# A change to a kernel

A Trainium2 kernel in Tile for eight cores. Each change is traced through the code before it is run; then its result is given, and at the end why.

## The inputs

From the reference program:

~~~python
kernel_name = 'mk_decoder_preln_d1_seqx_r8_921ffb'
~~~

The reference program's inputs, by name, type and shape, before any split over the cores:

~~~text
x: bfloat16 [16, 256, 128]
ctx_1024: bfloat16 [16, 1601, 128]
L0_attn_Wq: bfloat16 [128, 128]
L0_attn_bq: bfloat16 [128]
L0_attn_Wk: bfloat16 [128, 128]
L0_attn_bk: bfloat16 [128]
L0_attn_Wv: bfloat16 [128, 128]
L0_attn_bv: bfloat16 [128]
L0_attn_Wo: bfloat16 [128, 128]
L0_attn_bo: bfloat16 [128]
L0_xattn_prefix_k: bfloat16 [10, 128]
L0_xattn_prefix_v: bfloat16 [10, 128]
L0_ffn_wg: bfloat16 [64, 128]
L0_ffn_shared_w1: bfloat16 [768, 128]
L0_ffn_shared_w2: bfloat16 [128, 384]
L0_ffn_expert_w1: bfloat16 [64, 768, 128]
L0_ffn_expert_w2: bfloat16 [64, 128, 384]
~~~

## The kernel

This version passes the check below.

~~~python
from contextlib import ExitStack
import numpy as np
import ml_dtypes
from concourse import mybir
import concourse.bass as bass
from concourse.kernels.custom_comms.mesh import (
    tile_mesh_allgather_device,
    tile_mesh_alltoall_device,
)
BF = mybir.dt.bfloat16
F16 = mybir.dt.float16
F32 = mybir.dt.float32
I16 = mybir.dt.int16
I32 = mybir.dt.int32
ALU = mybir.AluOpType
ACT = mybir.ActivationFunctionType
AX = mybir.AxisListType
RG = [list(range(8))]
SHARD = ("core_a", "core_b", "hbm")
CAP = 160
def input_shard_spec():
    return {
        "x": (SHARD, None, None),
        "ctx_1024": (SHARD, None, None),
        "L0_ffn_expert_w1": (SHARD, None, None),
        "L0_ffn_expert_w2": (SHARD, None, None),
    }
def _consts():
    P = np.arange(128)
    ident = np.eye(128)
    upper = (P[:, None] <= P[None, :]).astype(np.float32)
    e, t = P // 32, P % 32
    same = e[:, None] == e[None, :]
    strict = (same & (t[:, None] < t[None, :])).astype(np.float32)
    incl = (same & (t[:, None] <= t[None, :])).astype(np.float32)
    causal = np.where(P[None, :] <= P[:, None], 0.0, -1e30)
    ones = np.ones((128, 128))
    tile128 = (t * 128.0 + 256.0)[:, None]
    cb = np.concatenate([ident, causal, ones, upper, strict, incl, tile128, tile128], 1)
    inv = 1.0 / 10000.0 ** (np.arange(0, 128, 2, dtype=np.float32) / 128)
    fr = np.repeat(np.arange(256, dtype=np.float32)[:, None] * inv[None], 2, -1)
    cos, sin = np.cos(fr).T, np.sin(fr).T
    sin = sin * np.where(P % 2 == 0, -1.0, 1.0)[:, None]
    ch = np.concatenate([cos, sin], 1)
    s = np.tile(P[:, None], (1, 5)).astype(np.float32)
    s[:, 4] = 128 + P % 32
    cf = np.concatenate([s, (e * 160.0)[:, None], (e[:, None] == np.arange(4)[None, :]) * 1.0], 1)
    return cb.astype(ml_dtypes.bfloat16), ch.astype(np.float16), cf.astype(np.float32)
def kernel(tc, ins, outs):
    E = mybir.EngineType
    with tc.manual_schedule(engines={E.DVE, E.PE, E.Activation}):
        _kernel(tc, ins, outs)
def _kernel(tc, ins, outs):
    E = mybir.EngineType
    nc = tc.nc
    out = outs[0]
    g = lambda n: ins["L0_" + n]
    x, ctx = ins["x"], ins["ctx_1024"]
    cb_np, ch_np, cf_np = _consts()
    cb_d = nc.inline_tensor(cb_np, name="cb_const")
    ch_d = nc.inline_tensor(ch_np, name="ch_const")
    cf_d = nc.inline_tensor(cf_np, name="cf_const")
    xall = nc.dram_tensor("xall", [4352, 192], F16)
    nc.scalar.preload_act_table_set("natural_log_exp_and_others")
    pid = nc.vector.partition_id()
    es = ExitStack()
    per = es.enter_context(tc.sbuf_pool(name="per", bufs=1))
    pre_cm = tc.sbuf_pool(name="pre", bufs=1)
    pre = pre_cm.__enter__()
    sp, aq, pq = nc.sync.dma_start, nc.scalar.dma_start, nc.gpsimd.dma_start
    V, S, T = nc.vector, nc.scalar, nc.tensor
    eps = per.tile([128, 1], F32, name="eps")
    scr = per.tile([128, 1], F32, name="scr")
    ident16 = per.tile([128, 128], F16, name="ident16")
    xb = per.tile([128, 2, 2, 128], BF, name="xb")
    ch = per.tile([128, 512], F16, name="ch")
    cb = per.tile([128, cb_np.shape[1]], BF, name="cb")
    cf = per.tile([128, cf_np.shape[1]], F32, name="cf")
    wq = per.tile([128, 4, 128], BF, name="wqkvo")
    wsw = per.tile([128, 2, 128], BF, name="wsw")
    bc = per.tile([128, 8], BF, name="bc")
    bcf = per.tile([128, 4], F32, name="bcf")
    bor = per.tile([1, 128], BF, name="bor")
    zrow = per.tile([1, 192], F16, name="zrow")
    va = [pre.tile([128, 13, 129], BF, name=f"va{b}") for b in range(2)]
    kl = [pre.tile([128, 128], BF, name=f"kl{b}") for b in range(2)]
    wgn = pre.tile([64, 128], BF, name="wgn")
    w1n = per.tile([128, 9, 2, 3, 128], BF, name="w1n")
    w2n = per.tile([128, 9, 384], BF, name="w2n")
    V.memset(eps[:], 1e-5)
    for b in range(2):
        V.memset(va[b][:, :, 128:129], 1.0)
    nc.gpsimd.memset(ident16[:], 0.0)
    nc.gpsimd.affine_select(
        out=ident16[:], in_=ident16[:], compare_op=ALU.not_equal, fill=1.0, base=0, pattern=[[-1, 128]], channel_multiplier=1)
    sp(out=xb[:, 0], in_=x[0, :, :].rearrange("(t p) c -> p t c", p=128))
    aq(out=wq[:, 0, :], in_=g("attn_Wq")[:, :])
    aq(out=wq[:, 1, :], in_=g("attn_Wk")[:, :])
    sp(out=xb[:, 1], in_=x[1, :, :].rearrange("(t p) c -> p t c", p=128))
    col = lambda n: g(n)[:].rearrange("(p o) -> p o", o=1)
    for i, n in enumerate(["attn_bq", "attn_bk"]):
        pq(out=bc[:, i : i + 1], in_=col(n))
        src = g(n)[:].rearrange("(p two) -> two p", two=2)
        dst = bc[:, 2 + i : 3 + i].rearrange("(p two) o -> two p o", two=2)
        for j in range(2):
            pq(out=dst[j], in_=src[1 - j].rearrange("(p o) -> p o", o=1))
    sp(out=ch[:], in_=ch_d[:, :])
    aq(out=wq[:, 2, :], in_=g("attn_Wv")[:, :])
    sp(out=cb[:], in_=cb_d[:, :])
    aq(out=wq[:, 3, :], in_=g("attn_Wo")[:, :])
    pq(out=bc[:, 4:5], in_=col("attn_bv"))
    pq(out=bor[:], in_=g("attn_bo")[:].rearrange("(o p) -> o p", o=1))
    for b in range(2):
        sp(out=va[b][0:65, 12, 0:128], in_=ctx[b, 1536:1601, :])
        sp(out=kl[b][0:65, :], in_=ctx[b, 1536:1601, :])
    for b in range(2):
        sp(out=va[b][:, 0:12, 0:128], in_=ctx[b, 0:1536, :].rearrange("(p j) c -> p j c", j=12))
        pq(out=kl[b][65:75, :], in_=g("xattn_prefix_k")[:, :])
        pq(out=va[b][65:75, 12, 0:128], in_=g("xattn_prefix_v")[:, :])
    sp(out=wgn[:], in_=g("ffn_wg")[:, :])
    sp(out=cf[:], in_=cf_d[:, :])
    sp(out=w1n[:, 8], in_=g("ffn_shared_w1")[:, :].rearrange("(a p f) h -> p a f h", a=2, p=128))
    sp(out=w2n[:, 8], in_=g("ffn_shared_w2")[:, :])
    for e in (0, 2, 4, 6, 1, 3, 5, 7):
        sp(out=w1n[:, e], in_=g("ffn_expert_w1")[e, :, :].rearrange("(a p f) h -> p a f h", a=2, p=128))
        if e == 0:
            sp(out=w2n[:, 0:8], in_=g("ffn_expert_w2")[:, :, :].rearrange("e h f -> h e f"))
    cosT, sinT = ch[:, 0:256], ch[:, 256:512]
    ident, causal, ones, upper, strict, incl = (cb[:, i * 128 : i * 128 + 128] for i in range(6))
    tile128 = cb[:, 768:770]
    s_k = lambda k: cf[:, k : k + 1]
    off160 = cf[:, 5:6]
    sel4 = cf[:, 6:10]
    M = per.tile([128, 2, 129], BF, name="M")
    iota_t = per.tile([128, 4096], I16, name="iota_t")
    iota_j = per.tile([128, 640], I16, name="iota_j")
    nc.gpsimd.memset(zrow[:], 0.0)
    pq(out=xall[128:129, :], in_=zrow[:])
    ps1_cm = tc.psum_pool(name="ps1", bufs=1)
    ps = ps1_cm.__enter__()
    NB = dict(S=3, B=2, C=1, T=2)
    def bk(tag, shape, dt=F32, name="bk"):
        return ps.tile(shape, dt, name=name, tag=tag, bufs=NB[tag])
    class Norm:
        def __init__(self, src, dst, name):
            n = len(src)
            self.src, self.dst, self.n = src, dst, n
            self.st = per.tile([128, n, 6], F32, name=name + "st")
            self.mv = per.tile([128, n, 2], F32, name=name + "mv")
            self.rs = per.tile([128, 2, n], F32, name=name + "rs")
        def stats(self, t):
            V.bn_stats(self.st[:, t, :], self.src[t])
            V.bn_aggr(self.mv[:, t, :], self.st[:, t, :])
        def rstd(self):
            S.activation(self.rs[:, 0, :], self.mv[:, :, 1], ACT.Ln, bias=eps[:])
            S.activation(self.rs[:, 1, :], self.rs[:, 0, :], ACT.Exp, scale=-0.5)
        def apply(self, t):
            V.tensor_scalar(
                out=self.dst[t], in0=self.src[t], scalar1=self.mv[:, t, 0:1], scalar2=self.rs[:, 1, t : t + 1],
                op0=ALU.subtract, op1=ALU.mult)
        def front(self):
            for t in range(self.n):
                V.bn_stats(self.st[:, t, :], self.src[t])
            for t in range(self.n):
                V.bn_aggr(self.mv[:, t, :], self.st[:, t, :])
            self.rstd()
        def back(self):
            for t in range(self.n):
                self.apply(t)
    kT = [pre.tile([128, 13 * 128], BF, name=f"kT{b}") for b in range(2)]
    wT = per.tile([128, 81 * 128], BF, name="wT")
    eidx = [8, 0, 2, 4, 6, 1, 3, 5, 7]
    w1T = lambda e, i: wT[:, (eidx.index(e) * 9 + i) * 128 : (eidx.index(e) * 9 + i + 1) * 128]
    w2T = lambda e, f: w1T(e, 6 + f)
    blocks = []
    for b in range(2):
        for j in range(13):
            if j < 12:
                blocks.append((kT[b], j * 128, va[b][:, j, 0:128], 128))
            else:
                blocks.append((kT[b], j * 128, kl[b][0:75, :], 75))
    for n, e in enumerate(eidx):
        for i in range(9):
            src = w1n[:, e, i // 3, i % 3, :] if i < 6 else w2n[:, e, :].rearrange("h (p f) -> h f p", f=3)[:, i - 6, :]
            blocks.append((wT, (n * 9 + i) * 128, src, 128))
    units = []
    for bl in blocks:
        if units and units[-1][0][0] is bl[0] and len(units[-1]) < 8:
            units[-1].append(bl)
        else:
            units.append([bl])
    pend = []
    def flush(eng):
        if pend:
            dst, o, w, tp = pend.pop()
            if eng is S:
                S.copy(dst[:, o : o + w], tp[:, 0:w])
            else:
                V.tensor_copy(dst[:, o : o + w], tp[:, 0:w])
    def fill(engs, alloc=None):
        for c in engs:
            flush(S if c == "S" else V)
            if units:
                u = units.pop(0)
                tp = alloc("U", [128, 1024], BF, "tp") if alloc else bk("T", [128, 1024], BF, "tp")
                w = 0
                for dst, o, src, kk in u:
                    T.transpose(tp[:, w : w + kk], src, ident[0:kk, 0:kk])
                    w += kk
                pend.append((u[0][0], u[0][1], w, tp))
    B2 = range(2)
    h1 = pre.tile([128, 4, 128], F16, name="h1")
    l1 = [Norm([xb[:, b, t, :] for t in B2], [h1[:, 2 * b + t, :] for t in B2], f"l1{b}") for b in B2]
    for b in B2:
        l1[b].front()
    d, s = (v.rearrange("p i (c two) -> p i c two", two=2) for v in (wsw[:], wq[:, 0:2, :]))
    S.copy(d[:, :, :, 0], s[:, :, :, 1])
    S.copy(d[:, :, :, 1], s[:, :, :, 0])
    for b in B2:
        l1[b].back()
    V.tensor_copy(bcf[:], bc[:, 0:4])
    hT = pre.tile([128, 512], F16, name="hT")
    for b in B2:
        hp = bk("CB"[b], [128, 256], F16, "hp")
        for t in B2:
            T.transpose(hp[:, t * 128 : (t + 1) * 128], h1[:, 2 * b + t, :], ident16[:])
        S.copy(hT[:, b * 256 : b * 256 + 256], hp[:])
    scale = 1.0 / float(np.sqrt(np.float32(128.0)))
    ra = [pre.tile([128, 2, 256], F16, name=f"ra{b}") for b in B2]
    rb = [pre.tile([128, 2, 256], F16, name=f"rb{b}") for b in B2]
    v = pre.tile([128, 4, 128], F16, name="v")
    pqu, pqs = {}, {}
    def rope_pe(b):
        o = slice(b * 256, b * 256 + 256)
        pqu[b], pqs[b] = bk("S", [128, 2, 256], F32, "pqu"), bk("SB"[b], [128, 2, 256], F32, "pqs")
        for dst, w in ((pqs[b], wsw), (pqu[b], wq)):
            for i in B2:
                T.matmul(dst[:, i, :], w[:, i, :], hT[:, o], start=True, stop=True)
        for i in B2:
            S.activation(ra[b][:, i, :], pqu[b][:, i, :], ACT.Identity, bias=bcf[:, i : i + 1])
    def rope_sin(b, i):
        V.scalar_tensor_tensor(
            out=rb[b][:, i, :], in0=pqs[b][:, i, :], scalar=bcf[:, 2 + i : 3 + i], in1=sinT, op0=ALU.add, op1=ALU.mult)
    def rope_cos(b):
        V.tensor_tensor(out=ra[b][:], in0=ra[b][:], in1=cosT.unsqueeze(1).to_broadcast([128, 2, 256]), op=ALU.mult)
    def rope_add(b):
        V.tensor_tensor(out=ra[b][:], in0=ra[b][:], in1=rb[b][:], op=ALU.add)
    def value():
        pv = bk("T", [128, 4, 128], F32, "pv")
        for t in range(4):
            T.matmul(pv[:, t, :], hT[:, t * 128 : (t + 1) * 128], wq[:, 2, :], start=True, stop=True)
        S.copy(v[:], pv[:])
    rope_pe(0)
    rope_pe(1)
    value()
    nc.gpsimd.tensor_copy(M[:, :, 128], tile128)
    nc.gpsimd.iota(iota_j[:, 0:512], pattern=[[160, 4], [1, 128]], base=0, channel_multiplier=0)
    nc.gpsimd.iota(iota_j[:, 512:640], pattern=[[160, 4], [1, 32]], base=128, channel_multiplier=0)
    for c in range(8):
        nc.gpsimd.iota(iota_t[:, c * 512 : c * 512 + 512], pattern=[[1, 512]], base=256 + c * 512, channel_multiplier=0)
    crow = pre.tile([128, 128], F32, name="crow")
    xc = pre.tile([128, 4, 128], F32, name="xc")
    def const_row():
        cps = bk("C", [128, 128], F32, "cps")
        T.matmul(cps[:], bc[:, 4:5].to_broadcast([128, 128]), wq[:, 3, :], start=True, stop=False)
        T.matmul(cps[:], ones[0:1, :], bor[:], start=False, stop=True)
        S.copy(crow[:], cps[:])
        for t in range(4):
            nc.gpsimd.tensor_tensor(out=xc[:, t, :], in0=xb[:, t // 2, t % 2, :], in1=crow[:], op=ALU.add)
    sums = per.tile([128, 2, 4], F32, name="sums")
    nm = per.tile([128, 2, 4], F32, name="nm")
    pr = [pre.tile([128, 384], F16, name=f"pr{b}") for b in B2]
    pT = [pre.tile([128, 384], F16, name=f"pT{b}") for b in B2]
    oT = [pre.tile([128, 256], F16, name=f"oT{b}") for b in B2]
    x1 = [per.tile([128, 2, 128], F32, name=f"x1_{b}") for b in B2]
    sc = {}
    hq = [pre.tile([128, 2, 128], F16, name=f"hq{b}") for b in B2]
    l2 = [Norm([x1[b][:, t, :] for t in B2], [hq[b][:, t, :] for t in B2], f"l2{b}") for b in B2]
    qT = [pre.tile([128, 256], F16, name=f"qT{b}") for b in B2]
    sls = (slice(0, 128), slice(128, 384))
    def scores(b):
        q, k = ra[b][:, 0, :], ra[b][:, 1, :]
        sc[b] = bk("B", [128, 384], F32, f"sc{b}")
        T.matmul(sc[b][:, 0:128], q[:, 0:128], k[:, 0:128], start=True, stop=False)
        T.matmul(sc[b][:, 0:128], ident, causal, start=False, stop=True)
        T.matmul(sc[b][:, 128:384], q[:, 128:256], k[:], start=True, stop=False)
        T.matmul(sc[b][:, 256:384], ident, causal, start=False, stop=True)
    def soft(b):
        for t, sl in enumerate(sls):
            V.tensor_reduce(out=nm[:, 0, 2 * b + t : 2 * b + t + 1], in_=sc[b][:, sl], axis=AX.X, op=ALU.max)
        V.tensor_scalar(
            out=nm[:, 1, 2 * b : 2 * b + 2], in0=nm[:, 0, 2 * b : 2 * b + 2], scalar1=-scale, scalar2=None, op0=ALU.mult)
        for t, sl in enumerate(sls):
            i = 2 * b + t
            S.activation(
                pr[b][:, sl], sc[b][:, sl], ACT.Exp, bias=nm[:, 1, i : i + 1], scale=scale, accum_out=sums[:, 0, i : i + 1])
    def ptrans(b):
        ptp = bk("S", [128, 384], F16, "ptp")
        for j in range(3):
            T.transpose(ptp[:, j * 128 : (j + 1) * 128], pr[b][:, j * 128 : (j + 1) * 128], ident16[:])
        V.tensor_copy(pT[b][:], ptp[:])
    def pvmul(b):
        op = bk("S", [128, 256], F32, "op")
        T.matmul(op[:], v[:, 2 * b, :], pT[b][:, 0:256], start=True, stop=False)
        T.matmul(op[:, 128:256], v[:, 2 * b + 1, :], pT[b][:, 256:384], start=False, stop=True)
        S.copy(oT[b][:], op[:])
        V.reciprocal(sums[:, 1, 2 * b : 2 * b + 2], sums[:, 0, 2 * b : 2 * b + 2])
    def oproj(b):
        pw = bk("S", [128, 2, 128], F32, "pw")
        for t in B2:
            T.matmul(pw[:, t, :], oT[b][:, t * 128 : (t + 1) * 128], wq[:, 3, :], start=True, stop=True)
        for t in B2:
            V.scalar_tensor_tensor(
                out=x1[b][:, t, :], in0=pw[:, t, :], scalar=sums[:, 1, 2 * b + t : 2 * b + t + 1], in1=xc[:, 2 * b + t, :],
                op0=ALU.mult, op1=ALU.add)
        l2[b].front()
    def query(b):
        l2[b].back()
        hp = bk("CB"[b], [128, 256], F16, "hp2")
        for t in B2:
            T.transpose(hp[:, t * 128 : (t + 1) * 128], hq[b][:, t, :], ident16[:])
        S.copy(qT[b][:], hp[:])
    rope_sin(0, 0)
    rope_sin(0, 1)
    rope_cos(0)
    rope_add(0)
    scores(0)
    fill("S")
    rope_sin(1, 0)
    rope_sin(1, 1)
    soft(0)
    rope_cos(1)
    rope_add(1)
    fill("S")
    scores(1)
    const_row()
    ptrans(0)
    soft(1)
    pvmul(0)
    ptrans(1)
    fill("S")
    oproj(0)
    pvmul(1)
    fill("S")
    query(0)
    oproj(1)
    fill("S")
    x2 = [per.tile([128, 2, 128], F32, name=f"x2_{b}") for b in B2]
    x2h = [per.tile([128, 2, 128], F16, name=f"x2h_{b}") for b in B2]
    dg = pre.tile([128, 4, 128], BF, name="dg")
    mx = per.tile([128, 4, 5], F32, name="mx")
    rd = per.tile([128, 4], F32, name="rd")
    xp = [pre.tile([128, 13, 128], F16, name=f"xp{u}") for u in range(4)]
    qu = lambda u: qT[u // 2][:, (u % 2) * 128 : (u % 2 + 1) * 128]
    po = {}
    sqt = {}
    def sq_pe(u, c):
        n = min(512, 1611 - c * 512)
        sqt[u, c] = bk("S", [128, 512], F32, "sq")
        T.matmul(sqt[u, c][:, 0:n], qu(u), kT[u // 2][:, c * 512 : c * 512 + n], start=True, stop=True)
    def sq_max(u, c):
        V.reduce_max(mx[:, u, c : c + 1], sqt[u, c][:, 0 : min(512, 1611 - c * 512)], axis=AX.X)
    def sq_end(u):
        V.tensor_reduce(out=mx[:, u, 4:5], in_=mx[:, u, 0:4], axis=AX.X, op=ALU.max, negate=True)
        V.tensor_scalar(out=dg[:, u, :], in0=ident, scalar1=mx[:, u, 4:5], scalar2=None, op0=ALU.mult)
    def sq(u, c):
        sq_pe(u, c)
        sq_max(u, c)
        if c == 3:
            sq_end(u)
    def sT(u, gi):
        j0 = gi * 4
        n = min(4, 13 - j0)
        kk = 128 if gi < 3 else 75
        s_ = bk("B", [128, 4, 128], F32, "sT")
        for j in range(j0, j0 + n):
            T.matmul(s_[0:kk, j - j0, :], kT[u // 2][:, j * 128 : j * 128 + kk], qu(u), start=True, stop=False)
            T.matmul(s_[0:kk, j - j0, :], ones[:, 0:kk], dg[:, u, :], start=False, stop=True)
        S.activation(xp[u][0:kk, j0 : j0 + n, :], s_[0:kk, 0:n, :], ACT.Exp)
    def pvx(u, gi):
        if gi == 0:
            po[u] = bk("C", [128, 129], F32, "po")
        j0 = gi * 4
        for j in range(j0, min(j0 + 4, 13)):
            kk = 128 if j < 12 else 75
            T.matmul(po[u][:], xp[u][0:kk, j, :], va[u // 2][0:kk, j, :], start=(j == 0), stop=(j == 12))
    def x2u(u):
        b, t = u // 2, u % 2
        V.reciprocal(rd[:, u : u + 1], po[u][:, 128:129])
        V.scalar_tensor_tensor(
            out=x2[b][:, t, :], in0=po[u][:, 0:128], scalar=rd[:, u : u + 1], in1=x1[b][:, t, :], op0=ALU.mult, op1=ALU.add)
    xs = per.tile([128, 4, 192], F16, name="xs")
    hT3 = per.tile([128, 512], F16, name="hT3")
    mk = per.tile([128, 4, 64], BF, name="mk")
    wgT = per.tile([128, 64], BF, name="wgT")
    x2T = per.tile([128, 512], F16, name="x2T")
    m8 = per.tile([128, 4, 8], F32, name="m8")
    nmx = per.tile([128, 4], F32, name="nmx")
    rep = per.tile([128, 4, 64], F32, name="rep")
    ex = per.tile([128, 4, 64], F32, name="ex")
    e8 = per.tile([128, 4, 8], F32, name="e8")
    den = per.tile([128, 2, 4], F32, name="den")
    l3 = [Norm([x2[b][:, t, :] for t in B2], [xs[:, 2 * b + t, 0:128] for t in B2], f"l3{b}") for b in B2]
    lp = {}
    def gate_pe(b):
        hp = bk("S", [128, 256], F16, "hp3")
        for t in B2:
            T.transpose(hp[:, t * 128 : (t + 1) * 128], xs[:, 2 * b + t, 0:128], ident16[:])
        S.copy(hT3[:, b * 256 : b * 256 + 256], hp[:])
    def gate_lp(b):
        lp[b] = bk("S", [128, 2, 64], F32, "lp")
        for t in B2:
            o = b * 256 + t * 128
            T.matmul(lp[b][:, t, :], hT3[:, o : o + 128], wgT[:], start=True, stop=True)
    def top8(b):
        r = slice(2 * b, 2 * b + 2)
        for t in B2:
            V.max(m8[:, 2 * b + t, :], lp[b][:, t, :])
        for t in B2:
            V.match_replace(rep[:, 2 * b + t, :], m8[:, 2 * b + t, :], lp[b][:, t, :], -3.0e38)
        V.tensor_tensor(out=mk[:, r, :], in0=rep[:, r, :], in1=lp[b][:], op=ALU.is_lt)
        V.tensor_scalar(out=nmx[:, r], in0=m8[:, r, 0], scalar1=-1.0, scalar2=None, op0=ALU.mult)
    def gexp(b):
        for t in B2:
            i = 2 * b + t
            S.activation(e8[:, i, :], m8[:, i, :], ACT.Exp, bias=nmx[:, i : i + 1], accum_out=den[:, 0, i : i + 1])
            S.activation(ex[:, i, :], lp[b][:, t, :], ACT.Exp, bias=nmx[:, i : i + 1])
    def gw(b):
        r = slice(2 * b, 2 * b + 2)
        V.tensor_scalar(out=den[:, 0, r], in0=den[:, 0, r], scalar1=1.1920929e-07, scalar2=None, op0=ALU.max)
        V.reciprocal(den[:, 1, r], den[:, 0, r])
        V.tensor_tensor(out=ex[:, r, :], in0=ex[:, r, :], in1=mk[:, r, :], op=ALU.mult)
        V.tensor_tensor(
            out=xs[:, r, 128:192], in0=ex[:, r, :], in1=den[:, 1, r].unsqueeze(2).to_broadcast([128, 2, 64]), op=ALU.mult)
    xv = xall[256:4352, :].rearrange("(r b t p) c -> b r t p c", r=8, b=2, t=2)
    def publish(b):
        tile_mesh_allgather_device(
            tc, xv[b], xs[:, 2 * b : 2 * b + 2, :], "R p t c -> S R t p c", replica_groups=RG, stream=f"h{b}")
    for c in range(4):
        sq_pe(0, c)
        sq_max(0, c)
        if c == 1:
            query(1)
    sq_end(0)
    for c in range(4):
        sq(1, c)
    fill("S")
    for gi in range(4):
        sT(0, gi)
        sq(2, gi)
    fill("S")
    for gi in range(4):
        sT(1, gi)
        if gi < 2:
            pvx(0, 2 * gi)
            pvx(0, 2 * gi + 1)
        if gi == 1:
            x2u(0)
        sq(3, gi)
    fill("S")
    tpg = bk("T", [128, 64], BF, "tpg")
    T.transpose(tpg[:], wgn[:], ident[0:64, 0:64])
    for gi in range(4):
        sT(2, gi)
        if gi < 2:
            pvx(1, 2 * gi)
            pvx(1, 2 * gi + 1)
        if gi == 1:
            x2u(1)
            l3[0].stats(0)
            l3[0].stats(1)
    sT(3, 0)
    sT(3, 1)
    for gi in range(4):
        pvx(2, gi)
    S.copy(wgT[:], tpg[:])
    l3[0].rstd()
    sT(3, 2)
    l3[0].back()
    sT(3, 3)
    x2u(2)
    l3[1].stats(0)
    gate_pe(0)
    for gi in range(4):
        pvx(3, gi)
    gate_lp(0)
    fill("S")
    x2u(3)
    l3[1].stats(1)
    l3[1].rstd()
    fill("S")
    top8(0)
    l3[1].back()
    gexp(0)
    gate_pe(1)
    fill("S")
    gw(0)
    publish(0)
    gate_lp(1)
    top8(1)
    snd = per.tile([128, 2, 128], BF, name="snd")
    cp = bk("S", [128, 2, 128], F32, "cp")
    for gg in B2:
        lm = mk[:].rearrange("p t (e g) -> p (t e) g", g=2)[:, :, gg]
        T.matmul(cp[:, gg, :], lm, upper, start=True, stop=True)
    V.tensor_copy(snd[:], cp[:])
    with tc.collective(replica_groups=RG, shared_outs=[M[:]], sems=1, stream="m") as cc:
        (recv,) = cc.sems
        inc = 0
        for gg in B2:
            inc += cc.remote_dma_broadcast_einops(
                M[:, gg, 0:128], snd[:, gg, :], remote_sem=recv, rearrange="R (t S e) f -> S (e R t) f", sizes=dict(t=4, e=4))
        cc.wait_inc(recv, inc, acquire=[M[:]])
    gexp(1)
    gw(1)
    publish(1)
    nc.scalar.activation(scr[:], eps[:], ACT.Silu)
    for b in B2:
        nc.gpsimd.tensor_copy(x2h[b][:], x2[b][:])
    fill("SVSS")
    while units or pend:
        fill("S")
    for b in B2:
        xt = bk("C", [128, 256], F16, "xt")
        for t in B2:
            T.transpose(xt[:, t * 128 : (t + 1) * 128], x2h[b][:, t, :], ident16[:])
        S.copy(x2T[:, b * 256 : b * 256 + 256], xt[:])
    ps1_cm.__exit__(None, None, None)
    pre_cm.__exit__(None, None, None)
    ps2 = es.enter_context(tc.psum_pool(name="ps2", bufs=1, reuse_waits="tile"))
    moe = es.enter_context(tc.sbuf_pool(name="moe", bufs=1, reuse_waits="tile"))
    NB2 = dict(Q=4, U=2, X=1, Y=1)
    def b2(tag, shape, dt=F32, name="b2"):
        return ps2.tile(shape, dt, name=name, tag=tag, bufs=NB2[tag])
    gs = moe.tile([128, 3, 512], BF, name="gs")
    rng = moe.tile([128, 2, 2], F32, name="rng")
    H = [moe.tile([128, 2, 640], BF, name=f"H{gg}") for gg in B2]
    idf = moe.tile([128, 10], F32, name="idf")
    idi = moe.tile([128, 10], I32, name="idi")
    wsl = moe.tile([128, 10], F32, name="wsl")
    ST = moe.tile([128, 12, 2, 1024], BF, name="ST")
    xg = moe.tile([128, 10, 192], F16, name="xg")
    XT = [moe.tile([128, 4, 160], F16, name=f"XT{gg}") for gg in B2]
    GT = [moe.tile([128, 3, 4, 160], BF, name=f"GT{gg}") for gg in B2]
    Yw = moe.tile([128, 10, 128], BF, name="Yw")
    sup = {}
    def shared_up(f):
        a, c = b2("U", [128, 512], name="sa"), b2("U", [128, 512], name="sc2")
        T.matmul(c[:], w1T(8, 3 + f), hT3[:], start=True, stop=True)
        T.matmul(a[:], w1T(8, f), hT3[:], start=True, stop=True)
        sl = moe.tile([128, 512], BF, name="sl", bufs=2)
        S.activation(sl[:], c[:], ACT.Silu)
        sup[f] = a, sl
    def shared_mul(f):
        V.tensor_tensor(out=gs[:, f, :], in0=sup[f][0][:], in1=sup[f][1][:], op=ALU.mult)
    bp = b2("Y", [128, 2, 2], name="bp")
    T.matmul(bp[:, 0, :], strict, M[:, :, 127], start=True, stop=True)
    T.matmul(bp[:, 1, :], incl, M[:, :, 127], start=True, stop=True)
    V.tensor_scalar(out=rng[:], in0=bp[:], scalar1=float(CAP), scalar2=off160, op0=ALU.min, op1=ALU.add)
    G = {}
    def masks(gg):
        V.tensor_scalar(out=H[gg][:, 0, :], in0=iota_j[:], scalar1=rng[:, 0, gg : gg + 1], scalar2=None, op0=ALU.is_ge)
        V.tensor_scalar(
            out=H[gg][:, 1, :], in0=iota_j[:], scalar1=rng[:, 1, gg : gg + 1], scalar2=-1.0, op0=ALU.is_ge, op1=ALU.mult)
        V.tensor_scalar(
            out=M[:, gg, 0:128], in0=M[:, gg, 0:128], scalar1=bp[:, 0, gg : gg + 1], scalar2=255.0, op0=ALU.add, op1=ALU.min)
    def gmul(n):
        gg, k = done[n]
        G[n] = b2("Q", [128, 129], name="G")
        for h in B2:
            T.matmul(G[n][:], H[gg][:, h, k * 128 : (k + 1) * 128], M[:, gg, :], start=(h == 0), stop=(h == 1))
    def slots(n):
        gg, k = done[n]
        kk = gg * 5 + k
        jk = moe.tile([128, 128], BF, name="jk", bufs=2)
        V.tensor_scalar(
            out=jk[:], in0=G[n][:, 0:128], scalar1=s_k(k), scalar2=G[n][:, 128:129], op0=ALU.is_le, op1=ALU.add,
            accum_out=idf[:, kk : kk + 1])
        V.tensor_copy(idi[:, kk : kk + 1], idf[:, kk : kk + 1])
        nc.gpsimd.indirect_dma_start(
            xg[:, kk, :], None, xall[:, :], bass.IndirectOffsetOnAxis(ap=idi[:, kk : kk + 1], axis=0))
    stv = iota_t[:].rearrange("p (h c i f) -> p h i c f", h=2, c=4, i=2)
    stx = lambda kk, hi: kk if not hi else 10 + kk // 5
    def onehot(kk, i, hi=0, at=None):
        V.tensor_scalar(
            out=ST[:, stx(kk, hi) if at is None else at, i, :].rearrange("p (c f) -> p c f", c=4), in0=stv[:, hi, i],
            scalar1=idf[:, kk : kk + 1], scalar2=None, op0=ALU.is_equal)
    def weight(n):
        gg, k = done[n]
        kk = gg * 5 + k
        if k < 4:
            V.tensor_copy(wsl[:, kk : kk + 1], xg[:, kk, bass.ds(pid * 8 + (128 + 2 * k + gg), 1)])
        else:
            jw = moe.tile([128, 4], F32, name="jw", bufs=2)
            wv = moe.tile([128, 8], F32, name="wv", bufs=2)
            V.tensor_copy(wv[:], xg[:, kk, bass.ds(pid * 8 + 128, 8)])
            V.scalar_tensor_tensor(
                out=jw[:], in0=wv[:].rearrange("p (k g) -> p k g", g=2)[:, :, gg], scalar=1.0, in1=sel4, op0=ALU.mult, op1=ALU.mult,
                accum_out=wsl[:, kk : kk + 1])
    def xpose(n):
        gg, k = done[n]
        kk = gg * 5 + k
        xq = b2("X", [128, 128], F16, "xq")
        T.transpose(xq[:], xg[:, kk, 0:128], ident16[:])
        if k < 4:
            S.copy(XT[gg][:, k, 0:128], xq[:])
        else:
            S.copy(XT[gg][:, :, 128:160], xq[:].rearrange("p (e s) -> p e s", e=4))
    def up(n):
        gg, k = done[n]
        e = k * 2 + gg
        c, a = b2("U", [128, 3, 160], name="ec"), b2("U", [128, 3, 160], name="ea")
        for f in range(3):
            T.matmul(c[:, f, :], w1T(e, 3 + f), XT[gg][:, k, :], start=True, stop=True)
        for f in range(3):
            T.matmul(a[:, f, :], w1T(e, f), XT[gg][:, k, :], start=True, stop=True)
        sl = moe.tile([128, 3, 160], BF, name="sle", bufs=2)
        S.activation(sl[:], c[:], ACT.Silu)
        V.tensor_tensor(out=GT[gg][:, :, k, :], in0=a[:], in1=sl[:], op=ALU.mult)
    def down(n):
        gg, k = done[n]
        kk = gg * 5 + k
        y = b2("Y", [128, 128], name="y")
        if k < 4:
            for f in range(3):
                T.matmul(y[:], GT[gg][:, f, k, 0:128], w2T(k * 2 + gg, f), start=(f == 0), stop=(f == 2))
        else:
            for kq in range(4):
                for f in range(3):
                    T.matmul(
                        y[32 * kq : 32 * kq + 32, :], GT[gg][:, f, kq, 128:160], w2T(kq * 2 + gg, f),
                        start=(f == 0), stop=(f == 2), tile_position=(0, 32 * kq))
        S.activation(Yw[:, kk, :], y[:], ACT.Copy, scale=wsl[:, kk : kk + 1])
    done = [(0, 4), (0, 0), (0, 1), (0, 2), (0, 3), (1, 4), (1, 0), (1, 1), (1, 2), (1, 3)]
    KK = [gg * 5 + k for gg, k in done]
    accs = {}
    def comb(i, hi, n, start, stop, tag="Q", at=None):
        for h in B2:
            qi = (i, hi, h)
            if start:
                accs[qi] = b2(tag[h % len(tag)], [128, 512], name="acc")
            T.matmul(
                accs[qi][:], Yw[:, KK[n], :], ST[:, stx(KK[n], hi) if at is None else at, i, h * 512 : h * 512 + 512],
                start=start, stop=stop)
    so = [moe.tile([128, 8, 256], BF, name=f"so{i}") for i in B2]
    def evac(i, hi, h, eng):
        dst = so[i][:, 4 * hi + 2 * h : 4 * hi + 2 * h + 2, :].rearrange("p c f -> p (c f)")
        if eng is S:
            S.copy(dst, accs[i, hi, h][:])
        else:
            V.tensor_copy(dst, accs[i, hi, h][:])
    masks(0)
    for n in range(4):
        gmul(n)
    slots(0)
    gmul(4)
    slots(1)
    shared_up(0)
    slots(2)
    masks(1)
    gmul(5)
    gmul(6)
    slots(3)
    gmul(7)
    slots(4)
    shared_mul(0)
    gmul(8)
    slots(5)
    gmul(9)
    shared_up(1)
    slots(6)
    shared_mul(1)
    slots(7)
    slots(8)
    shared_up(2)
    slots(9)
    shared_mul(2)
    fl = moe.tile([128, 2, 4], BF, name="fl")
    fi = moe.tile([1, 9], I32, name="fi")
    V.tensor_scalar(
        out=fl[:], in0=idf[:].rearrange("p (g k) -> p g k", k=5)[:, :, 0:4], scalar1=2303.5, scalar2=None, op0=ALU.is_gt)
    def flags():
        fp_ = b2("Y", [1, 8], name="flp")
        T.matmul(fp_[:], ones[:, 0:1], fl[:].rearrange("p g k -> p (g k)"), start=True, stop=True)
        V.tensor_copy(fi[:, 0:8], fp_[:])
        with nc.allow_low_precision("counts up to 1024"):
            V.tensor_reduce(out=fi[:, 8:9], in_=fp_[:], axis=AX.X, op=ALU.add)
        return nc.values_load(
            fi[0:1, 8:9], engines=[E.PE, E.DVE], min_val=0, max_val=1024, skip_runtime_bounds_check_because="a count")
    order = [1, 2, 3, 4, 0, 6, 7, 8, 9, 5]
    ready, low = [], [[], []]
    def step_down(n):
        weight(n)
        down(n)
        ready.append(n)
    def step_comb(i, n):
        comb(i, 0, n, not low[i], len(low[i]) == 9)
        low[i].append(n)
    xpose(0)
    xpose(1)
    onehot(KK[1], 0)
    up(1)
    xpose(2)
    flag = flags()
    onehot(KK[2], 0)
    up(2)
    xpose(3)
    step_down(1)
    for n in (3, 4, 6, 7, 8, 9):
        onehot(KK[n], 0)
        up(n)
        if n == 4:
            xpose(5)
        if n < 9:
            xpose(6 if n == 4 else n + 1)
        old = list(ready)
        ready.clear()
        for m in old:
            step_comb(0, m)
        if n == 6:
            step_down(4)
            onehot(KK[0], 0)
            step_down(0)
        else:
            step_down(n - 1)
    onehot(KK[5], 0)
    onehot(KK[0], 0, 1)
    onehot(KK[5], 0, 1)
    for m in ready:
        step_comb(0, m)
    ready.clear()
    step_down(9)
    step_down(5)
    comb(0, 1, 0, True, False, "U")
    for n in range(2):
        onehot(KK[order[n]], 1)
        step_comb(1, order[n])
    step_comb(0, 9)
    step_comb(0, 5)
    comb(0, 1, 5, False, True, "U")
    def rare(i):
        with tc.If(flag > 0):
            for n in range(1, 10):
                if n != 5:
                    onehot(KK[n], i, 1, KK[n])
                    comb(i, 1, n, False, True, at=KK[n])
    def finish(i):
        rare(i)
        for hi in B2:
            evac(i, hi, 0, S)
            evac(i, hi, 1, V)
        ri = moe.tile([128, 8, 256], BF, name=f"ri{i}")
        tile_mesh_alltoall_device(tc, ri[:], so[i][:], replica_groups=RG, stream=f"a{i}")
        return ri
    def total(i, ri):
        fo = moe.tile([128, 2, 128], BF, name=f"fo{i}")
        fp = [b2("U", [128, 128], name="fp") for t in B2]
        for t in B2:
            tok = bass.ds(i * 256 + t, 128, step=2)
            for f in range(3):
                T.matmul(fp[t][:], gs[:, f, tok], w2T(8, f), start=(f == 0), stop=False)
            T.matmul(fp[t][:], x2T[:, tok], ident16[:], start=False, stop=False)
        for t in B2:
            for r in range(8):
                T.matmul(fp[t][:], ri[:, r, bass.ds(t, 128, step=2)], ident, start=False, stop=(r == 7))
        S.copy(fo[:, 0, :], fp[0][:])
        V.tensor_copy(fo[:, 1, :], fp[1][:])
        og = moe.tile([128, 8, 256], BF, name=f"og{i}")
        tile_mesh_allgather_device(
            tc, og[:], fo[:].rearrange("p t c -> p (t c)"), "R p f -> S p R f", replica_groups=RG, stream=f"o{i}")
        nc.sync.dma_start(out=out[:, :, :].rearrange("(r b) (p t) c -> b p r (t c)", b=2, t=2)[i], in_=og[:])
    ri0 = finish(0)
    for n in (0, 5):
        onehot(KK[n], 1, 1)
    for n in order[2:]:
        onehot(KK[n], 1)
        step_comb(1, n)
    for m in (0, 5):
        comb(1, 1, m, m == 0, m == 5, "XY")
    ri1 = finish(1)
    total(0, ri0)
    total(1, ri1)
    es.close()
~~~

## The check

Each version is built for the chip and then run in the instruction-level simulator with its race detector on. The run must end, and the outputs must be finite and agree with the reference within bounds. A version can fail by a data race, a semaphore race, a deadlock, NaN or inf, wrong values, a read of memory that it has not written, or a refusal by the build. The simulator fills memory that was never written with NaN and refuses most reads of bytes that still belong to an earlier tile. Tile gives a tile its slot at its first write; tiles of one tag take their slots in the order in which the code first writes them, while other ready work may be reordered; a deadlock over slots is found when the kernel is built. The race detector takes semaphore waits and drains, with what follows from them, as order. Queue order serves between TensorE's matmuls and transposes, except in the row-tile case below; on another engine it does not order a compute instruction's write after an earlier compute instruction's read, whatever the distance. It also counts as data races, when nothing orders them, two engines on one PSUM bank and 32-partition quadrant, reads included; two matmuls from different row tiles of one tiling mode into one bank and quadrant; and two Pool instructions in which different Q7 cores both read or both write the same 16 partitions, the cores being counted from each operand's start partition. A wait on an engine's compute instruction covers its earlier compute instructions. Most reads of SBUF or PSUM bytes last written under another tensor's name are refused, padding included.

## Change 1, to the kernel above

~~~diff
--- before.py
+++ after.py
@@ -202,7 +202,7 @@
             flush(S if c == "S" else V)
             if units:
                 u = units.pop(0)
-                tp = alloc("U", [128, 1024], BF, "tp") if alloc else bk("T", [128, 1024], BF, "tp")
+                tp = alloc("XY"[len(units) % 2], [128, 1024], BF, "tp") if alloc else bk("T", [128, 1024], BF, "tp")
                 w = 0
                 for dst, o, src, kk in u:
                     T.transpose(tp[:, w : w + kk], src, ident[0:kk, 0:kk])
@@ -469,34 +469,36 @@
             x2u(1)
             l3[0].stats(0)
             l3[0].stats(1)
+    l3[0].rstd()
     sT(3, 0)
+    S.copy(wgT[:], tpg[:])
+    l3[0].back()
     sT(3, 1)
-    for gi in range(4):
+    for gi in range(2):
         pvx(2, gi)
-    S.copy(wgT[:], tpg[:])
-    l3[0].rstd()
+    gate_pe(0)
     sT(3, 2)
-    l3[0].back()
+    for gi in range(2, 4):
+        pvx(2, gi)
     sT(3, 3)
+    gate_lp(0)
     x2u(2)
     l3[1].stats(0)
-    gate_pe(0)
+    top8(0)
     for gi in range(4):
         pvx(3, gi)
-    gate_lp(0)
+    gexp(0)
     fill("S")
     x2u(3)
     l3[1].stats(1)
     l3[1].rstd()
-    fill("S")
-    top8(0)
-    l3[1].back()
-    gexp(0)
-    gate_pe(1)
-    fill("S")
     gw(0)
     publish(0)
+    l3[1].back()
+    fill("S")
+    gate_pe(1)
     gate_lp(1)
+    fill("S")
     top8(1)
     snd = per.tile([128, 2, 128], BF, name="snd")
     cp = bk("S", [128, 2, 128], F32, "cp")
@@ -517,14 +519,8 @@
     nc.scalar.activation(scr[:], eps[:], ACT.Silu)
     for b in B2:
         nc.gpsimd.tensor_copy(x2h[b][:], x2[b][:])
-    fill("SVSS")
-    while units or pend:
-        fill("S")
-    for b in B2:
-        xt = bk("C", [128, 256], F16, "xt")
-        for t in B2:
-            T.transpose(xt[:, t * 128 : (t + 1) * 128], x2h[b][:, t, :], ident16[:])
-        S.copy(x2T[:, b * 256 : b * 256 + 256], xt[:])
+    fill("SS")
+    flush(S)
     ps1_cm.__exit__(None, None, None)
     pre_cm.__exit__(None, None, None)
     ps2 = es.enter_context(tc.psum_pool(name="ps2", bufs=1, reuse_waits="tile"))
@@ -656,6 +652,7 @@
     gmul(4)
     slots(1)
     shared_up(0)
+    fill("S", b2)
     slots(2)
     masks(1)
     gmul(5)
@@ -667,14 +664,23 @@
     gmul(8)
     slots(5)
     gmul(9)
+    fill("S", b2)
     shared_up(1)
+    fill("S", b2)
     slots(6)
     shared_mul(1)
     slots(7)
     slots(8)
     shared_up(2)
+    while units or pend:
+        fill("S", b2)
     slots(9)
     shared_mul(2)
+    for b in B2:
+        xt = b2("XY"[b], [128, 256], F16, "xt")
+        for t in B2:
+            T.transpose(xt[:, t * 128 : (t + 1) * 128], x2h[b][:, t, :], ident16[:])
+        S.copy(x2T[:, b * 256 : b * 256 + 256], xt[:])
     fl = moe.tile([128, 2, 4], BF, name="fl")
     fi = moe.tile([1, 9], I32, name="fi")
     V.tensor_scalar(
@@ -696,19 +702,22 @@
     def step_comb(i, n):
         comb(i, 0, n, not low[i], len(low[i]) == 9)
         low[i].append(n)
+    def hot(n):
+        for i in B2:
+            onehot(KK[n], i)
     xpose(0)
     xpose(1)
-    onehot(KK[1], 0)
+    hot(1)
     up(1)
     xpose(2)
     flag = flags()
-    onehot(KK[2], 0)
     up(2)
+    hot(2)
     xpose(3)
     step_down(1)
     for n in (3, 4, 6, 7, 8, 9):
-        onehot(KK[n], 0)
         up(n)
+        hot(n)
         if n == 4:
             xpose(5)
         if n < 9:
@@ -717,24 +726,25 @@
         ready.clear()
         for m in old:
             step_comb(0, m)
+            step_comb(1, m)
         if n == 6:
             step_down(4)
-            onehot(KK[0], 0)
+            hot(0)
             step_down(0)
         else:
             step_down(n - 1)
-    onehot(KK[5], 0)
-    onehot(KK[0], 0, 1)
-    onehot(KK[5], 0, 1)
-    for m in ready:
+    hot(5)
+    for i in B2:
+        for n in (0, 5):
+            onehot(KK[n], i, 1)
+    old = list(ready)
+    for m in old:
         step_comb(0, m)
-    ready.clear()
     step_down(9)
     step_down(5)
+    for m in old:
+        step_comb(1, m)
     comb(0, 1, 0, True, False, "U")
-    for n in range(2):
-        onehot(KK[order[n]], 1)
-        step_comb(1, order[n])
     step_comb(0, 9)
     step_comb(0, 5)
     comb(0, 1, 5, False, True, "U")
@@ -770,11 +780,8 @@
             tc, og[:], fo[:].rearrange("p t c -> p (t c)"), "R p f -> S p R f", replica_groups=RG, stream=f"o{i}")
         nc.sync.dma_start(out=out[:, :, :].rearrange("(r b) (p t) c -> b p r (t c)", b=2, t=2)[i], in_=og[:])
     ri0 = finish(0)
-    for n in (0, 5):
-        onehot(KK[n], 1, 1)
-    for n in order[2:]:
-        onehot(KK[n], 1)
-        step_comb(1, n)
+    step_comb(1, 9)
+    step_comb(1, 5)
     for m in (0, 5):
         comb(1, 1, m, m == 0, m == 5, "XY")
     ri1 = finish(1)
~~~

### Trace

**Step 1. Hunks.**
- `fill`: with `alloc`, the tag goes from "U" to `"XY"[len(units) % 2]`.
- Gate section: `l3[0].rstd()`, the `wgT` copy, `gate_pe(0)`, `gate_lp(0)`, `top8(0)` and `gexp(0)` move earlier; `pvx(2, ·)` is split; `gw(0)` and `publish(0)` precede `l3[1].back()`. Tags S, B, C, T; tiles `xs`, `hT3`, `wgT`.
- End of `ps1`: the draining loop and the `xt` block go; `fill("SS")` and `flush(S)` remain.
- Dispatch: three `fill("S", b2)`, a drain loop, and the `xt` block under X and Y.
- Expert loop: `hot(n)` writes both halves of `ST`; both accumulators of `i` advance together.
- Tail: `ready` is copied, `step_comb(1, 8)` moves, and only 9 and 5 follow `finish(0)`.

**Step 2. How many units cross the pool change?** Each `kT` has 13 blocks, giving 8+5, so two units each. `wT` has 81 blocks, giving 11 units. The total is 15, numbered 0 to 14. Five fills run before the `x2` allocation, three in the attention loops, then one after `gexp(0)`, one after `l3[1].back()`, one after `gate_lp(1)`, and two in `fill("SS")`: 13. Units 13 and 14 remain. `flush(S)` empties `pend`, so no `ps1` tile is read after `ps1_cm.__exit__`. Sources `w1n`, `w2n`, `cb` and destination `wT` are all in `per`, not the closed `pre`. Unit 13 holds blocks 72–79 and unit 14 block 80, all of expert 7. Shared expert 8 is blocks 0–8, units 4 and 5, copied long before `shared_up(0)`.

**Step 3. Which bank does the first new fill take?** `units.pop(0)` runs first, leaving `len(units)` = 1, so the tag is "Y". Y has one buffer, and `bp` holds it. `bp` is still read by `masks(1)`, written later in the code: `scalar1=bp[:, 0, gg : gg + 1]`. Is this a cycle? The transposes of unit 13 wait for the release of `bp`, hence for `masks(1)` on VectorE. The VectorE queue up to there is `masks(0)`, `slots(0)`, `slots(1)`, `slots(2)`, `masks(1)`. `slots(2)` reads `G[2]`, produced by `gmul(2)`, which stands before the fill on TensorE. `masks(1)` reads `iota_j`, `rng`, `M` and `bp`, none produced by a TensorE instruction after the fill. So VectorE reaches the release alone, and TensorE only stalls, with `gmul(5)` behind it. The slot is given at first write, and ready work on another engine may go on; the three engines under `manual_schedule` each have their own queue. The printed code does not show whether that context imposes a joint order over them; under per-engine order there is no cycle.

**Step 4. Remaining new fills.** After `gmul(9)`: `flush(S)` copies unit 13 from Y, then unit 14 takes X (`len` = 0), which nothing has held. After `shared_up(1)`: unit 14 is copied out and `units` is empty. The `while` loop runs zero trips. The tile is [128, 1024] bf16, 2048 bytes, one bank. Unit 14 writes 128 columns and `flush` reads `tp[:, 0:w]` with w = 128, so no unwritten word is read.

**Step 5. Is `xt` legal in X and Y, and `x2T` ready?** X is free after unit 14's copy and Y after unit 13's. `x2h` is in `per`, written by the GpSimd copies earlier. `xt` is F16 like its input and `ident16`. `S.copy(x2T…)` precedes `total`, the only reader. `flags` then takes Y after the copy of `xt` for b = 1, and `xpose(0)` takes X after b = 0. Order of first writes in Y: `bp`, unit 13, `xt`, `flp`, `y`, and last the high accumulator of i = 1, h = 1. All later holders start after the earlier one's last read in code.

**Step 6. Gate section inputs.** `l3[0].rstd()` reads `mv` of both tiles; `stats(0)` and `stats(1)` stand at `gi == 1` of the preceding loop. `l3[0].back()` follows. `gate_lp(0)` reads `wgT`, copied after `sT(3, 0)`, and `hT3`, copied in `gate_pe(0)`. `top8(0)` follows `gate_lp(0)`; `gexp(0)` reads `nmx` and `m8` from it; `gw(0)` comes after both. `l3[1].rstd()` stands after `stats(1)`. No value is read before its writer.

**Step 7. Slots in the gate section.** S has 3: the `sq` tiles are all reduced by then, and `hp3`, `lp[0]`, `hp3`, `lp[1]`, `cp` follow; `cp` takes the place of `lp[0]`'s successor in rotation, and `lp[0]` is last read in `gexp(0)`. `lp[1]`, read by `gexp(1)` after `cp`, keeps its own slot, and no further S tile is written. C: `po[2]` starts after `x2u(1)`, and `po[3]` after `x2u(2)`. B: `sT(3, 2)` reuses the bank whose Exp is `sT(3, 0)`'s. T: `tpg` and one pending `tp` fill two; `tpg` is copied before the next fill. The interrupted `po[2]` group (start at j = 0, stop at j = 12) has its own bank, so the transposes between do not clear its bits: the Trainium skill limits a clear to the bank and quadrants written.

**Step 8. `publish(0)` against `l3[1].back()`.** The send reads `xs[:, 0:2, :]`; the normalisation writes `xs[:, 2:4, 0:128]`. These bytes are disjoint. The collective order h0, m, h1 is unchanged.

**Step 9. Loop counts.** `ready` is [1] at n = 3, [2] at 4, [3] at 6, [4, 0] at 7, [6] at 8, [7] at 9, then `old` = [8]. For i = 0: 1, 2, 3, 4, 0, 6, 7, 8, 9, 5, ten, with stop at 5. For i = 1: the same, with 9 and 5 after `finish(0)`. The stale `ready` is not read again. One-hots: `hot(1)`, `hot(2)`, `hot(n)` per trip, `hot(0)` at n = 6 before its use at n = 7, `hot(5)` after the loop. `step_down(0)` needs `GT[0]` for k = 0..3, filled by `up(1)` to `up(4)`.

**Step 10. Q banks and `ST` reuse.** Four accumulators now live together in Q's four slots. All ten `G` tiles are read by `slots` before `xpose(0)`, and no later Q tile exists. High accumulators use U for i = 0, after the last `up`, and X and Y for i = 1, after the last `xpose` and `step_down(5)`. `rare(0)` overwrites `ST[KK[n], 0]` only; pending `step_comb(1, 9)` and `(1, 5)` read half 1. High hots sit at indices 10 and 11 of 12.

**Step 11. Weighing.** No certain fault was found. The riskiest access is unit 13's transpose into Y while `bp` awaits `masks(1)`; it is closed by `slots(2)` and `masks(1)` needing only TensorE work issued before the fill. If the builder ordered the three engines jointly, a slot deadlock at build would come first. The forecast is a pass.

Verdict before the run: it passes the check (chance of passing: 70 in 100).

### Result

The version passed the check.

## Why change 1 passed

A near version deadlocked:

~~~text
concourse.bass_interp.DeadlockException: Deadlock detected!
Core 0, ins I-863, BassTilePoolBoundary (release boundary of pool ps1) from kernel.py::523 deadlocked waiting for instruction I-927, InstTensorCopy from kernel.py::197 to complete in instruction I-863
Core 0, ins I-863, BassTilePoolBoundary (release boundary of pool ps1) from kernel.py::523 deadlocked waiting for instruction I-1639, BassTileRelease from test.py::544 to start in instruction I-863
Core 0, ins I-865, BassTilePoolBoundary (alloc boundary of pool ps2) from kernel.py::525 deadlocked waiting for instruction I-863, BassTilePoolBoundary (release boundary of pool ps1) from kernel.py::523 to start in instruction I-865
[cut]
~~~

From that version to this one:

~~~diff
--- before.py
+++ after.py
@@ -521,4 +521,5 @@
         nc.gpsimd.tensor_copy(x2h[b][:], x2[b][:])
     fill("SS")
+    flush(S)
     ps1_cm.__exit__(None, None, None)
     pre_cm.__exit__(None, None, None)
~~~

The place where it could most easily break is the pool change. `fill` leaves its newest tile in `pend`, and the copy out is done by a later `flush`. `fill("SS")` transposes the thirteenth of fifteen units into a T bank of `ps1` and leaves it pending. The added `flush(S)` copies it to `wT` before `ps1_cm.__exit__`; the two units still in `units` then take their banks from `ps2` through `b2`.

The near version lacked only that line. The next flush was then the one opening `fill("S", b2)` after `shared_up(0)`, written after the `ps2` allocation. The message shows the result: I-863, the release boundary of `ps1`, waits for I-927, an InstTensorCopy from `kernel.py::197`, and for a BassTileRelease, while I-865, the alloc boundary of `ps2`, waits for I-863. That I-927 is held behind I-865 is likely; the printed part of the message does not show that edge.

The rule comes from the message: a pool's release boundary waits for the accessors of its tiles, and the alloc boundary of the next pool on its bytes waits for it, so the last reader must not stand in its engine's fixed order behind work on that next pool's tiles. The earlier kernel kept this with `while units or pend:`, which drained everything first. The near version got no program, so nothing would reach a chip.

The trace in hindsight. The forecast was right. Step 2 decided it: five fills, then three, one, one, one and two make 13 of 15 units, and `flush(S)` empties `pend` before the pool closes. It did not say that without the line the build deadlocks.

Step 7 is false where it says "`cp` takes the place of `lp[0]`'s successor": with three S slots in rotation, `hp3`, `lp[0]`, `hp3`, `lp[1]`, `cp` puts `cp` in the slot of `lp[0]` itself. That is safe, as `gexp(0)` comes earlier.

Step 5 is false where it says that all later holders of Y start after the earlier one's last read in code: unit 13's transposes are written before `masks(1)`, which still reads `bp`, as step 3 says.

Step 3 left open whether the builder orders the three engines jointly. The pass shows that unit 13 waiting in Y for `bp` makes no deadlock here.

To carry over. When work that leaves a tile pending is split across a Tile pool's exit, count the items by hand and check that the last read of every tile of the old pool is written before the exit.
